# A change to a kernel

A Trainium2 kernel in Tile for eight cores. Each change is traced through the code before it is run; then its result is given, and at the end why.

## The inputs

From the reference program:

~~~python
kernel_name = 'mk_xattn_ffn_d1_seqx_r4_6b7252'
~~~

The reference program's inputs, by name, type and shape, before any split over the cores:

~~~text
x: bfloat16 [2, 512, 1024]
ctx_4096: bfloat16 [2, 1024, 1024]
L0_xattn_x1_scale: bfloat16 [1]
L0_xattn_x1_zp: bfloat16 [1]
L0_xattn_x2_scale: bfloat16 [1]
L0_xattn_x2_zp: bfloat16 [1]
L0_ffn_gate_w: bfloat16 [8, 1024]
L0_ffn_base_w: bfloat16 [1024, 1024]
L0_ffn_base_b: bfloat16 [1024]
L0_ffn_lora_A: bfloat16 [8, 16, 1024]
L0_ffn_lora_B: bfloat16 [8, 1024, 16]
~~~

## The kernel

This version passes the check below.

~~~python
from concourse import bass, mybir
from concourse.libnrt import PhysicalAddress, get_dma_mask_from_physical, logical_to_physical_core_id
from concourse.masks import make_identity
F32 = mybir.dt.float32
BF16 = mybir.dt.bfloat16
F16 = mybir.dt.float16
ALU = mybir.AluOpType
AF = mybir.ActivationFunctionType
ET = mybir.EngineType
P = 128
D = 1024
E = 8
R = 16
EPS = 1e-5
OFF = 1024.0
HALF = 512
Q = 256
AG = R + 1
QR = 32
CQ = (1, 0, 2, 3)
def input_shard_spec():
    return {
        "x": ("core_a", ("core_b", "hbm"), None),
        "ctx_4096": ("core_a", None, None),
        "L0_ffn_lora_B": (None, ("core_a", "core_b", "hbm"), None),
        "L0_ffn_lora_A": (("core_a", "core_b", "hbm"), None, None),
        "L0_ffn_gate_w": (("core_a", "core_b", "hbm"), None),
    }
def _phys(logical, arm):
    return logical_to_physical_core_id(logical % 128, arm.node_id_4, trn_type="TRN2")
def kernel(tc, ins, outs):
    nc = tc.nc
    out = outs[0][:, :, :].flatten_outer_dims()
    x = ins["x"][:, :, :].flatten_outer_dims()
    ctx = ins["ctx_4096"][:, :, :].flatten_outer_dims()
    W = ins["L0_ffn_base_w"][:, :]
    Bv = ins["L0_ffn_base_b"]
    A = ins["L0_ffn_lora_A"][:, :, :]
    LB, G = ins["L0_ffn_lora_B"][:, :, :], ins["L0_ffn_gate_w"][:, :]
    sc = [ins[f"L0_xattn_{n}"] for n in ("x1_scale", "x2_scale", "x2_zp", "x1_zp")]
    v, s, g, pe, sy = nc.vector, nc.scalar, nc.gpsimd, nc.tensor, nc.sync
    with (
        tc.sbuf_pool(name="const", bufs=1) as cp,
        tc.sbuf_pool(name="work", bufs=1) as wp,
        tc.psum_pool(name="pst", bufs=3) as pst,
        tc.psum_pool(name="psm", bufs=1) as psm,
    ):
        def col(nm, n=1, dt=F32):
            return cp.tile([P, n], dt, name=nm)
        eva = wp.tile([P, 8, 9, AG + 1], BF16, name="eva")
        ev = [wp.tile([P, 8, 8, QR], BF16, name=f"ev{q}") for q in range(4)]
        BT = wp.tile([P, 8, 1, P], BF16, name="BT")
        res = [wp.tile([P, 8, Q], BF16, name=f"res{q}") for q in range(4)]
        mine = [wp.tile([P, Q], BF16, name=f"mine{q}") for q in range(4)]
        srow = cp.tile([1, 4], BF16, name="srow")
        idh = cp.tile([P, P], F16, name="idh")
        W2 = 2 * QR
        wa = wp.tile([W2 + AG, D], BF16, name="wa")
        def load_scal(eng, i):
            eng.dma_start(srow[:, i : i + 1], sc[i][:].rearrange("(a b) -> a b", b=1))
        with tc.manual_schedule():
            for i in (0, 3):
                load_scal(g, i)
            g.dma_start(wa[W2 + R :, :], G)
            zt = cp.tile([P, HALF], BF16, name="zt")
            v.memset(zt[:], 0.0)
            bvt = wp.tile([P, D], BF16, name="bvt")
            v.memset(bvt[:], 0.0)
            g.dma_start(bvt[0:1], Bv[:].rearrange("(a b) -> a b", a=1))
            make_identity(nc, idh[:])
        with (
            tc.manual_schedule(),
            tc.collective(
                replica_groups=[list(range(8))],
                shared_outs=[t[:] for t in [eva, BT] + ev + res],
                sems=14,
            ) as cc,
        ):
            nhalf = col("nhalf")
            v.memset(nhalf[:], -0.5)
            R2 = cp.tile([P, P], BF16, name="R2")
            v.memset(R2[:], 0.0)
            ws = wp.tile([P, D], BF16, name="ws")
            v.memset(ws[2 * QR :], 0.0)
            onesm = cp.tile([P, P], BF16, name="onesm")
            v.memset(onesm[:], 1.0)
            sha = wp.tile([P, 9, QR + AG + 1], BF16, name="sha")
            v.memset(sha[:, :, QR + AG :], 0.0)
            xt = wp.tile([P, D], BF16, name="xt")
            cv = ctx.rearrange("(h p j) n -> p h j n", h=2, j=4)
            ct = [wp.tile([P, 2, D], BF16, name=f"ct{c}") for c in range(4)]
            lbt = wp.tile([P, E, R], BF16, name="lbt")
            def load_ctx(lo, hi):
                c, n = lo // 2048, hi - lo
                sy.dma_start(
                    ct[c][:].rearrange("p j n -> p (j n)")[:, lo % 2048 : lo % 2048 + n],
                    cv[:, c // 2].rearrange("p j n -> p (j n)")[:, lo % 4096 : lo % 4096 + n],
                )
            Wv = W.rearrange("(q r i) d -> q r i d", q=4, i=QR)
            def load_w(eng, dst, pair):
                pid = eng.partition_id()
                eng.dma_start(dst, Wv[pair : pair + 2, bass.ds(pid, 1)].rearrange("q r i d -> q (r i) d"))
            for h in range(2):
                sy.dma_start(xt[:, h * HALF : (h + 1) * HALF], x[:, h * HALF : (h + 1) * HALF])
            load_ctx(0, 1408)
            load_scal(sy, 1)
            load_scal(sy, 2)
            load_ctx(1408, 2048)
            load_ctx(2 * D, 3 * D)
            sy.dma_start(wa[W2 : W2 + R, :], A.rearrange("e r d -> (e r) d"))
            for j in range(3, 8):
                load_ctx(j * D, (j + 1) * D)
            warm = col("warm")
            s.activation(warm[:], zt[:, 0:1], AF.Sigmoid)
            onesc = col("onesc", 1, F16)
            v.memset(onesc[:], 1.0)
            onesr = cp.tile([1, P], BF16, name="onesr")
            v.memset(onesr[:], 1.0)
            wmean = cp.tile([P, 8, QR], BF16, name="wmean")
            v.memset(wmean[:], 0.0)
            v.memset(wa[0:1, 0:Q], 0.0)
            load_w(s, wa[0:W2], 0)
            sy.dma_start(lbt[:], LB.rearrange("e p r -> p e r"))
            load_w(sy, ws[0:W2], 2)
            idb = cp.tile([P, P], BF16, name="idb")
            dummy = psm.tile([P, HALF], F32, name="o1")
            def keep_warm(n):
                for _ in range(n):
                    pe.matmul(dummy[:], zt[:, 0:P], zt[:], start=True, stop=True)
            smt = psm.tile([P, HALF], F32, name="sm")
            scal = psm.tile([P, 8], F32, name="o0")
            keep_warm(7)
            pe.matmul(scal[:, 0:3], onesr[:], srow[:, 0:3], start=True, stop=True)
            st1 = cp.tile([P, 2, 6], F32, name="st1")
            for h in range(2):
                v.bn_stats(st1[:, h, :], xt[:, h * HALF : (h + 1) * HALF])
            mv1 = col("mv1", 2)
            v.bn_aggr(mv1[:], st1[:])
            rs = col("rs", 2)
            zo = col("zo", 2)
            sv = col("sv")
            rs1, z1o, rs2, z2o = rs[:, 0:1], zo[:, 0:1], rs[:, 1:2], zo[:, 1:2]
            rstd1 = col("rstd1")
            ve1 = col("ve1")
            nm1 = col("nm1")
            v.tensor_scalar(ve1[:], mv1[:, 1:2], EPS, None, op0=ALU.add)
            g.tensor_tensor(rstd1[:], ve1[:], nhalf[:], op=ALU.pow)
            v.reciprocal(rs[:], scal[:, 0:2])
            v.tensor_scalar(z2o, scal[:, 2:3], OFF, None, op0=ALU.add)
            v.tensor_copy(sv[:], scal[:, 0:1])
            keep_warm(1)
            v.tensor_scalar(nm1[:], mv1[:, 0:1], -1.0, None, op0=ALU.mult)
            rcs, cs0, hif, ff, cs = (col(nm) for nm in ("rcs", "cs0", "hif", "ff", "cs"))
            hib = col("hib", 1, BF16)
            L = cp.tile([P, P], BF16, name="L")
            v.tensor_mul(rcs[:], rs1, rs2)
            v.tensor_mul(cs0[:], sv[:], scal[:, 1:2])
            pe.matmul(smt[:, 0:1], onesr[:], srow[:, 3:4], start=True, stop=True)
            keep_warm(1)
            v.tensor_copy(hib[:], rcs[:])
            nz1 = col("nz1")
            q2 = [wp.tile([P, 2, D], F16, name=f"q2_{c}") for c in range(4)]
            def p1(eng, b, lo=0, hi=D):
                o_, i_ = q2[b // 2][:, b % 2, lo:hi], ct[b // 2][:, b % 2, lo:hi]
                if eng is s:
                    s.activation(o_, i_, AF.Identity, scale=rs2, bias=z2o)
                else:
                    eng.tensor_scalar(o_, i_, rs2, z2o, op0=ALU.mult, op1=ALU.add)
            y = [psm.tile([P, HALF], F32, name=f"y{h}") for h in range(2)]
            q1 = wp.tile([P, D], F16, name="q1")
            q1T = wp.tile([P, 2, 4, P], F16, name="q1T")
            def p2(b, lo=0, hi=D):
                o_ = q2[b // 2][:, b % 2, lo:hi]
                v.tensor_scalar(o_, o_, OFF, OFF + 255.0, op0=ALU.max, op1=ALU.min)
            def mm1(b, hs=(0, 1)):
                for h in hs:
                    pe.matmul(
                        y[h][:],
                        q1T[:, b // 4, b % 4, :],
                        q2[b // 2][:, b % 2, h * HALF : (h + 1) * HALF],
                        start=False,
                        stop=b == 7,
                    )
            a1 = col("a1")
            v.tensor_mul(a1[:], rstd1[:], rs1)
            v.tensor_scalar(z1o, smt[:, 0:1], OFF, None, op0=ALU.add)
            v.tensor_copy(hif[:], hib[:])
            nb1 = col("nb1")
            v.tensor_scalar(nb1[:], nm1[:], a1[:], z1o, op0=ALU.mult, op1=ALU.add)
            v.tensor_copy(idb[:], idh[:])
            p1(s, 0)
            p1(g, 1)
            shw = wp.tile([P, 3, 8, QR], BF16, name="shw")
            tpa = pst.tile([P, 8, W2 + AG + 1], BF16, name="tp")
            for k in range(8):
                pe.transpose(tpa[:, k, 0 : W2 + AG], wa[:, k * P : (k + 1) * P], idb[0 : W2 + AG, 0 : W2 + AG])
            lg = smt[:, P : P + E * R].rearrange("p (e r) -> p e r", r=R)
            rsum = scal[:, 4:5]
            wsum = smt[:, 272 : 272 + QR + AG]
            tpq = [pst.tile([P, 4, P], F16, name="tp") for _ in range(2)]
            def quant(eng, h):
                sl = slice(h * HALF, (h + 1) * HALF)
                eng.tensor_scalar(q1[:, sl], xt[:, sl], a1[:], nb1[:], op0=ALU.mult, op1=ALU.add)
            def clamp(h):
                sl = slice(h * HALF, (h + 1) * HALF)
                v.tensor_scalar(q1[:, sl], q1[:, sl], OFF, OFF + 255.0, op0=ALU.max, op1=ALU.min)
                for j in range(4):
                    pe.transpose(tpq[h][:, j, :], q1[:, bass.ds(h * HALF + j, P, step=4)], idh[:])
            quant(v, 0)
            v.tensor_mul(ff[:], cs0[:], hif[:])
            quant(g, 1)
            clamp(0)
            v.tensor_scalar(L[:], idb[:], hif[:], None, op0=ALU.mult)
            for h in range(2):
                sl = slice(h * HALF, (h + 1) * HALF)
                pe.matmul(y[h][:], L[:], xt[:, sl], start=True, stop=False)
            p1(g, 3)
            p1(s, 2, 0, HALF)
            s.copy(sha[:, 0:8, 0 : QR + AG], tpa[:, :, QR : W2 + AG])
            p1(s, 2, HALF, D)
            p2(0)
            def put_q1T(lo, hi):
                v.tensor_scalar(q1T[:, 0, lo:hi], tpq[0][:, lo:hi], z1o, ff[:], op0=ALU.subtract, op1=ALU.mult)
            v.scalar_tensor_tensor(nz1[:], z1o, -1.0, ff[:], op0=ALU.mult, op1=ALU.mult)
            put_q1T(0, 2)
            for k in range(8):
                pe.matmul(wsum, onesm[:], sha[:, k, 0 : QR + AG], start=k == 0, stop=k == 7)
            mm1(0)
            clamp(1)
            p2(1)
            mm1(1)
            p1(s, 4, 0, HALF + Q)
            put_q1T(2, 4)
            p2(2)
            def add_rsum(lo, hi):
                for k in range(lo, hi):
                    pe.matmul(rsum, q1T[:, k // 4, k % 4, :], onesc[:], start=k == 0, stop=k == 7)
            add_rsum(0, 4)
            mm1(2)
            wdiag = cp.tile([QR, QR], F32, name="wdiag")
            wcol = cp.tile([QR, 1], F32, name="wcol")
            v.scalar_tensor_tensor(
                wdiag[:], wsum[0:QR, 0:QR], 1.0, idb[0:QR, 0:QR], op0=ALU.mult, op1=ALU.mult, accum_out=wcol[:]
            )
            p2(3)
            mm1(3)
            s.activation(q1T[:, 1], tpq[1][:], AF.Identity, scale=ff[:], bias=nz1[:])
            s.copy(sha[:, 8, QR : QR + AG], wsum[:, QR:])
            v.tensor_copy(sha[0:QR, 8, QR + AG :], wcol[:])
            p1(g, 4, HALF + Q, D)
            def send(i, dst, src):
                return cc.remote_dma_broadcast_einops(
                    dst, src, remote_sem=cc.sems[i], repeat="R p k q -> S p R k q", local_sem=cc.sems[3]
                )
            p1(g, 5, HALF, D)
            p1(g, 6, HALF, D)
            inc = send(0, eva[:], sha[:, :, QR:])
            p1(g, 7, HALF + Q, D)
            p2(4)
            mm1(4)
            p1(v, 5, 0, HALF)
            add_rsum(4, 8)
            p1(s, 6, 0, HALF)
            for h in (1, 0):
                p2(5, h * HALF, (h + 1) * HALF)
                mm1(5, (h,))
            v.reciprocal(cs[:], hif[:])
            p1(v, 7, 0, HALF)
            p1(s, 7, HALF, HALF + Q)
            s.copy(shw[:, 0], tpa[:, :, 0:QR])
            ecs = col("ecs")
            s.activation(R2[0:1], onesr[:], AF.Identity, scale=hif[0:1])
            s.activation(ecs[:], hif[:], AF.Square, scale=EPS**0.5)
            for h in range(2):
                p2(6, h * HALF, (h + 1) * HALF)
                mm1(6, (h,))
            sbt = cp.tile([P, 1, P], BF16, name="sbt")
            tpt = pst.tile([P, P], BF16, name="tp")
            tpw = psm.tile([P, 2, 8, QR], BF16, name="o1")
            def turn_w():
                for c in range(2):
                    for k in range(8):
                        rows = slice(c * QR, (c + 1) * QR)
                        pe.transpose(tpw[:, c, k], ws[:, k * P : (k + 1) * P], idb[:, rows])
            mrx = col("mrx")
            v.tensor_mul(mrx[:], mv1[:, 0:1], hif[:])
            nz2o = col("nz2o")
            v.tensor_scalar(nz2o[:], z2o, -1.0, None, op0=ALU.mult)
            for h in range(2):
                p2(7, h * HALF, (h + 1) * HALF)
                mm1(7, (h,))
            ctr = col("ctr")
            v.tensor_scalar(ctr[:], rsum, nz2o[:], mrx[:], op0=ALU.mult, op1=ALU.subtract)
            pe.transpose(tpt[:], lbt[:].rearrange("p e r -> p (e r)"), idb[:])
            turn_w()
            inc += send(0, ev[0][:], sha[:, 0:8, 0:QR])
            cc.wait_inc(cc.sems[0], inc, acquire=[eva[:], ev[0][:]])
            inc = send(1, ev[1][:], shw[:, 0])
            xr = wp.tile([P, D], BF16, name="xr")
            ss = col("ss", 2)
            v.tensor_scalar(xr[:, 0:HALF], y[0][:], ctr[:], None, op0=ALU.add, op1=ALU.add, accum_out=ss[:, 0:1])
            s.activation(xr[:, HALF:], y[1][:], AF.Identity, bias=ctr[:], accum_out=ss[:, 1:2])
            g.tensor_tensor(
                wmean[0:QR],
                idb[0:QR, 0:QR].unsqueeze(1).broadcast_to([QR, 8, QR]),
                eva[0:QR, :, 8, AG:].broadcast_to([QR, 8, QR]),
                op=ALU.mult,
            )
            ncz = col("ncz")
            corr = col("corr")
            v.tensor_mul(ncz[:], nz2o[:], cs[:])
            v.tensor_scalar(sbt[:, 0], tpt[:], 2.0, None, op0=ALU.mult)
            v.tensor_copy(shw[:, 1], tpw[:, 0])
            inc += send(1, BT[:], sbt[:])
            cc.wait_inc(cc.sems[1], inc, acquire=[ev[1][:], BT[:]])
            nmean = col("nmean")
            v.tensor_scalar(nmean[:], ss[:, 0:1], ss[:, 1:2], -1.0 / D, op0=ALU.add, op1=ALU.mult)
            v.tensor_mul(corr[:], rsum, ncz[:])
            junk = wp.tile([P, D], BF16, name="junk")
            vv = col("vv")
            s.activation(junk[:], xr[:], AF.Square, scale=D**-0.5, accum_out=vv[:])
            inc = send(2, ev[2][:], shw[:, 1])
            xrT = wp.tile([P, 8, P], BF16, name="xrT")
            def turn(h):
                tpx = pst.tile([P, 4, P], BF16, name="tp")
                for k in range(4):
                    pe.transpose(tpx[:, k, :], xr[:, (h * 4 + k) * P : (h * 4 + k + 1) * P], idb[:])
                v.tensor_copy(xrT[:, h * 4 : h * 4 + 4], tpx[:])
            turn(0)
            turn(1)
            dmean = cp.tile([P, P], BF16, name="dmean")
            m2 = col("m2")
            g.tensor_mul(m2[:], nmean[:], nmean[:])
            g.tensor_scalar(dmean[:], idb[:], nmean[:], 0.0, op0=ALU.mult, op1=ALU.add)
            v.tensor_copy(shw[:, 2], tpw[:, 1])
            g.tensor_scalar(m2[:], m2[:], -1.0, ecs[:], op0=ALU.mult, op1=ALU.add)
            rstd = col("rstd")
            vs = col("vs")
            g.tensor_add(vs[:], vv[:], m2[:])
            g.tensor_tensor(rstd[:], vs[:], nhalf[:], op=ALU.pow)
            def add_bias(lo, hi):
                h, sl = lo // HALF, slice(lo % HALF, (hi - 1) % HALF + 1)
                pe.matmul(y[h][:, sl], R2[:], bvt[:, lo:hi], start=False, stop=True, skip_group_check=True)
            add_bias(0, HALF)
            add_bias(HALF, HALF + Q)
            x2b = wp.tile([P, D], F32, name="x2b")
            def put_x2b(lo, hi):
                h, sl = lo // HALF, slice(lo % HALF, (hi - 1) % HALF + 1)
                s.activation(x2b[:, lo:hi], y[h][:, sl], AF.Identity, scale=cs[:], bias=corr[:])
            mbs = cp.tile([P, P], BF16, name="mbs")
            mb = psm.tile([P, P], F32, name="o1")
            cc.wait_inc(cc.sems[2], inc, acquire=[ev[2][:]])
            inc = send(7, ev[3][:, :, 0:4], shw[:, 2, 0:4])
            put_x2b(Q, HALF)
            lgg = pst.tile([P, E], F32, name="tp")
            def gates(ks):
                for k in ks:
                    pe.matmul(
                        lgg[:], dmean[:] if k == 8 else xrT[:, k, :], eva[:, :, k, R : R + 1], start=k == 0, stop=k == 7
                    )
            def lows(ks):
                for k in ks:
                    pe.matmul(
                        lg, dmean[:] if k == 8 else xrT[:, k, :], eva[:, :, k, 0:R], start=k == 0, stop=k == 7
                    )
            gates(range(4))
            lows(range(4))
            gates((8, 4, 5, 6, 7))
            lows((8, 4))
            pe.matmul(mb[:], onesm[:], dmean[:], start=True, stop=True)
            lows((5, 6, 7))
            s.copy(mbs[:], mb[:])
            o = [psm.tile([P, Q], F32, name=nm) for nm in ("o0", "o1", "y0", "y1")]
            xnT = wp.tile([P, 8, P], BF16, name="xnT")
            def mm2(q, ks=range(8)):
                for k in ks:
                    pe.matmul(o[q][:], (xnT if q else xrT)[:, k, :], ev[q][:, :, k, :], start=k == 0, stop=False)
                if not q and ks[-1] == 7:
                    pe.matmul(o[q][:], mbs[:], wmean[:], start=False, stop=False)
            top = col("top", 8)
            v.max(top[:], lgg[:])
            gl = col("gl", E)
            v.tensor_scalar(gl[:], lgg[:], 2.0, None, op0=ALU.mult)
            wm = col("wm", E)
            v.tensor_tensor(wm[:], lgg[:], top[:, 1:2].broadcast_to([P, E]), op=ALU.is_ge)
            z = col("z", E)
            v.scalar_tensor_tensor(
                z[:], gl[:], top[:, 0:1], top[:, 1:2].broadcast_to([P, E]), op0=ALU.subtract, op1=ALU.subtract
            )
            lowm = cp.tile([P, E, R], BF16, name="lowm")
            v.tensor_mul(lowm[:], lg, wm[:].unsqueeze(2).broadcast_to([P, E, R]))
            mm2(0, range(5))
            def centre(eng, lo, hi):
                eng.tensor_tensor(
                    xnT[:, lo:hi], xrT[:, lo:hi], mbs[:].unsqueeze(1).broadcast_to([P, hi - lo, P]), op=ALU.add
                )
            centre(g, 4, 8)
            centre(v, 0, 3)
            tpl = pst.tile([P, P], BF16, name="tp")
            pe.transpose(tpl[:], lowm[:].rearrange("p e r -> p (e r)"), idb[:])
            sg = cp.tile([P, E, R], F16, name="sg")
            s.activation(sg[:], z[:].unsqueeze(2).broadcast_to([P, E, R]), AF.Sigmoid, scale=rstd[:])
            lowT = cp.tile([P, P], BF16, name="lowT")
            v.tensor_copy(lowT[:], tpl[:])
            mm2(0, (5,))
            put_x2b(0, Q)
            sgT = pst.tile([P, P], F16, name="tp")
            pe.transpose(sgT[:], sg[:].rearrange("p e r -> p (e r)"), idh[:])
            mm2(0, (6, 7))
            wlT = cp.tile([P, P], BF16, name="wlT")
            v.tensor_mul(wlT[:], lowT[:], sgT[:])
            centre(v, 3, 4)
            def finish(q):
                cl = slice(CQ[q] * Q, (CQ[q] + 1) * Q)
                pe.matmul(o[q][:].rearrange("p (r d) -> p r d", r=2), wlT[:], BT[:, 2 * CQ[q] : 2 * CQ[q] + 2, 0, :], start=False, stop=True)
                v.scalar_tensor_tensor(mine[q][:], o[q][:], rstd[:], x2b[:, cl], op0=ALU.mult, op1=ALU.add)
            def sem(q, r):
                if r >= 4:
                    return cc.sems[(4, 5, 6, 0)[q]]
                if q < 2 and r == 1:
                    return cc.sems[12 + q]
                return cc.sems[8 + q]
            def target(arm):
                me = arm.logical % 8
                dst = _phys(arm.logical - me, arm)
                return me, PhysicalAddress.from_phys(dst), get_dma_mask_from_physical(arm.pa.phys, dst)
            def result(arm, q):
                me, pa, mask = target(arm)
                cc.remote_dma(
                    res[q][:, me, :],
                    mine[q][:],
                    remote_sem=sem(q, me),
                    pid=pa.pnc,
                    routing_id=pa.rid,
                    dma_engine_mask=mask,
                    local_sem=cc.sems[3],
                )
            mm2(1, (0,))
            finish(0)
            for arm in tc.SwitchCoreId([ET.Pool]):
                if arm.logical % 8:
                    result(arm, 0)
            inc += send(7, ev[3][:, :, 4:8], shw[:, 2, 4:8])
            cc.wait_inc(cc.sems[7], inc, acquire=[ev[3][:]])
            mm2(1, (1, 2, 4, 5, 6, 7, 3))
            finish(1)
            add_bias(HALF + Q, D)
            put_x2b(HALF, D)
            for q in (2, 3):
                mm2(q)
                finish(q)
            outv = out.rearrange("(r p) f -> p r f", p=P)
            sources = [sha[:], shw[:], sbt[:]] + [m[:] for m in mine]
            for arm in tc.SwitchCoreId([ET.Pool, ET.SP, ET.Activation]):
                me = arm.logical % 8
                base = arm.logical - me
                if me:
                    for q in (1, 2, 3):
                        result(arm, q)
                    cc.wait_inc(
                        cc.sems[3],
                        7 * g.remote_dma_broadcast_local_sem_inc + 4 * target(arm)[2].bit_count(),
                        acquire_for_writing=sources,
                        block_collective=True,
                    )
                else:
                    bits = [0] + [
                        get_dma_mask_from_physical(_phys(base + r, arm), arm.pa.phys).bit_count()
                        for r in range(1, 8)
                    ]
                    def store(eng, q, lo, hi):
                        src = res[q][:, lo:hi] if lo else mine[q][:].unsqueeze(1)
                        if lo:
                            cc.wait_inc(sem(q, lo), sum(bits[lo:hi]), acquire=[src])
                        eng.dma_start(outv[:, lo:hi, CQ[q] * Q : (CQ[q] + 1) * Q], src)
                    for eng, q, lo, hi in (
                        (g, 0, 0, 1),
                        (g, 0, 1, 2),
                        (g, 1, 0, 1),
                        (sy, 0, 2, 4),
                        (g, 1, 1, 2),
                        (sy, 0, 4, 8),
                        (s, 1, 2, 4),
                        (sy, 1, 4, 8),
                        (g, 2, 0, 1),
                        (g, 3, 0, 1),
                        (sy, 2, 1, 4),
                        (sy, 2, 4, 8),
                        (sy, 3, 1, 4),
                        (sy, 3, 4, 8),
                    ):
                        store(eng, q, lo, hi)
                    cc.wait_inc(
                        cc.sems[3],
                        7 * g.remote_dma_broadcast_local_sem_inc,
                        acquire_for_writing=sources[:3],
                        block_collective=True,
                    )
~~~

## The check

Each version is built for the chip and then run in the instruction-level simulator with its race detector on. The run must end, and the outputs must be finite and agree with the reference within bounds. A version can fail by a data race, a semaphore race, a deadlock, NaN or inf, wrong values, a read of memory that it has not written, or a refusal by the build. The simulator fills memory that was never written with NaN and refuses most reads of bytes that still belong to an earlier tile. Tile gives a tile its slot at its first write; tiles of one tag take their slots in the order in which the code first writes them, while other ready work may be reordered; a deadlock over slots is found when the kernel is built.

## Change 1, to the kernel above

~~~diff
--- before.py
+++ after.py
@@ -102,10 +102,10 @@
                 eng.dma_start(dst, Wv[pair : pair + 2, bass.ds(pid, 1)].rearrange("q r i d -> q (r i) d"))
             for h in range(2):
                 sy.dma_start(xt[:, h * HALF : (h + 1) * HALF], x[:, h * HALF : (h + 1) * HALF])
-            load_ctx(0, 1408)
+            load_ctx(0, 1440)
             load_scal(sy, 1)
             load_scal(sy, 2)
-            load_ctx(1408, 2048)
+            load_ctx(1440, 2048)
             load_ctx(2 * D, 3 * D)
             sy.dma_start(wa[W2 : W2 + R, :], A.rearrange("e r d -> (e r) d"))
             for j in range(3, 8):
@@ -142,20 +142,20 @@
             rs1, z1o, rs2, z2o = rs[:, 0:1], zo[:, 0:1], rs[:, 1:2], zo[:, 1:2]
             rstd1 = col("rstd1")
             ve1 = col("ve1")
-            nm1 = col("nm1")
             v.tensor_scalar(ve1[:], mv1[:, 1:2], EPS, None, op0=ALU.add)
             g.tensor_tensor(rstd1[:], ve1[:], nhalf[:], op=ALU.pow)
             v.reciprocal(rs[:], scal[:, 0:2])
             v.tensor_scalar(z2o, scal[:, 2:3], OFF, None, op0=ALU.add)
             v.tensor_copy(sv[:], scal[:, 0:1])
+            pe.matmul(smt[:, 0:1], onesr[:], srow[:, 3:4], start=True, stop=True)
             keep_warm(1)
-            v.tensor_scalar(nm1[:], mv1[:, 0:1], -1.0, None, op0=ALU.mult)
+            nrs = col("nrs")
+            v.scalar_tensor_tensor(nrs[:], mv1[:, 0:1], -1.0, rs1, op0=ALU.mult, op1=ALU.mult)
             rcs, cs0, hif, ff, cs = (col(nm) for nm in ("rcs", "cs0", "hif", "ff", "cs"))
             hib = col("hib", 1, BF16)
             L = cp.tile([P, P], BF16, name="L")
             v.tensor_mul(rcs[:], rs1, rs2)
             v.tensor_mul(cs0[:], sv[:], scal[:, 1:2])
-            pe.matmul(smt[:, 0:1], onesr[:], srow[:, 3:4], start=True, stop=True)
             keep_warm(1)
             v.tensor_copy(hib[:], rcs[:])
             nz1 = col("nz1")
@@ -181,13 +181,11 @@
                         start=False,
                         stop=b == 7,
                     )
+            v.tensor_scalar(z1o, smt[:, 0:1], OFF, None, op0=ALU.add)
             a1 = col("a1")
             v.tensor_mul(a1[:], rstd1[:], rs1)
-            v.tensor_scalar(z1o, smt[:, 0:1], OFF, None, op0=ALU.add)
-            v.tensor_copy(hif[:], hib[:])
             nb1 = col("nb1")
-            v.tensor_scalar(nb1[:], nm1[:], a1[:], z1o, op0=ALU.mult, op1=ALU.add)
-            v.tensor_copy(idb[:], idh[:])
+            v.scalar_tensor_tensor(nb1[:], nrs[:], rstd1[:], z1o, op0=ALU.mult, op1=ALU.add)
             p1(s, 0)
             p1(g, 1)
             shw = wp.tile([P, 3, 8, QR], BF16, name="shw")
@@ -207,6 +205,8 @@
                 for j in range(4):
                     pe.transpose(tpq[h][:, j, :], q1[:, bass.ds(h * HALF + j, P, step=4)], idh[:])
             quant(v, 0)
+            v.tensor_copy(hif[:], hib[:])
+            v.tensor_copy(idb[:], idh[:])
             v.tensor_mul(ff[:], cs0[:], hif[:])
             quant(g, 1)
             clamp(0)
~~~

### Trace

1. The hunks in order.
   - Hunk 1: `load_ctx(0, 1408)` and `load_ctx(1408, 2048)` become 1440 splits, touching `ct[0]` and the sync queue.
   - Hunk 2: `nm1` is dropped and `nrs` added (a [P,1] F32 const tile). The matmul into `smt[:, 0:1]` (PSUM tag `sm`) moves above one `keep_warm(1)`.
   - Hunk 3: the `z1o` write moves above `a1`. `nb1` is now formed from `nrs` and `rstd1`. The copies into `hif` and `idb` leave this place.
   - Hunk 4: `hif` and `idb` are written after `quant(v, 0)`.
   - No semaphore, wait or pool tag count changes.

2. Hunk 1, by numbers. The first call gives c = 0, n = 1440, columns 0..1440 of `ct[0]` and of `cv[:, 0]`. The second gives lo = 1440, c = 0, n = 608, columns 1440..2048. Together they make 2048 with no gap or overlap. `p1(s, 0)` reads flat columns 0..1024, inside the first piece; `p1(g, 1)` reads 1024..2048, which spans both, as it did with 1408. Tile's tracked writes cover both, so this hunk is sound.

3. The moved matmul. `pe.matmul(smt[:, 0:1], onesr[:], srow[:, 3:4], start=True, stop=True)` needs `onesr`, written by `v.memset(onesr[:], 1.0)` earlier, and `srow[:, 3:4]`, loaded by `load_scal(g, i)` with i = 3 in the first block. Does its start flag clear another open group in that bank? The Trainium skill's PSUM page states that a first matmul clears the bits of its whole bank over the quadrants written. `wsum` and `lg` share the `sm` tile but start later, and `scal` is tag `o0`, another bank. No group is open there at the new position.

4. The new name `nrs`. Its writer is `v.scalar_tensor_tensor(nrs[:], mv1[:, 0:1], -1.0, rs1, ...)`. `mv1` comes from `bn_aggr`, and `rs1` is `rs[:, 0:1]`, written by `v.reciprocal(rs[:], scal[:, 0:2])` above. All operands are SBUF [P,1] on the Vector engine, so there is no two-PSUM-input question. The value is -mean·rs1.

5. The new `nb1`: `nrs*rstd1 + z1o` = -mean·rs1·rstd1 + z1o. The old form was `nm1*a1 + z1o` with a1 = rstd1·rs1, which is the same value up to rounding. `z1o` is written just above from `smt[:, 0:1]`, after the matmul; `rstd1` by the GpSimd `pow` earlier. A search for leftover `nm1` reads finds none: only the old `nb1` line used it.

6. `hif`. New order: `quant(v, 0)`, the `hif` copy, the `idb` copy, then `v.tensor_mul(ff[:], cs0[:], hif[:])`. Are there readers between the old and new places? `p1(s, 0)` and `p1(g, 1)` read `rs2` and `z2o`; `quant` reads `a1`, `nb1`, `xt`. None reads `hif`. The later readers `ff`, `L`, `cs`, `R2`, `ecs` and `mrx` all follow the new line.

7. `idb`. Who reads it between the old place, just before `p1(s, 0)`, and the new one, after `quant(v, 0)`? Between them stands, unchanged:
   `tpa = pst.tile(...)`, then `for k in range(8): pe.transpose(tpa[:, k, 0 : W2 + AG], wa[:, k * P : (k + 1) * P], idb[0 : W2 + AG, 0 : W2 + AG])`.
   W2 + AG = 64 + 17 = 81, so k = 0, a middle k = 4 and k = 7 each read `idb[0:81, 0:81]`.

8. Does anything write `idb` before that loop? `idb = cp.tile([P, P], BF16, name="idb")` only names the tile. `make_identity(nc, idh[:])` writes `idh`, a different F16 tile. The only write of `idb` in the kernel is `v.tensor_copy(idb[:], idh[:])`, now after the loop in code order. Could the dependency tracking turn it round? Dependencies follow the traced order: a read with no earlier write has no producer to wait for, and the later copy becomes a write-after-read behind the eight transposes. So the transposes cannot receive the copied identity. Moreover the tile gets its slot at first write, and at these reads it has not had one.

9. Consequence: all eight transposes use an identity operand that was never written. `tpa` would feed `sha` and `shw[:, 0]`, and through them the gate, low-rank and weight paths on every core. NaN downstream would be a later symptom of the same read. The other `idb` readers (among them `L`, `wdiag`, `tpt`, `turn_w`) come after the new copy.

10. Weighing: the split, the matmul move and the `nrs` algebra close. The `idb` read before its only write is certain on every schedule and comes first, ahead of any NaN or wrong value. The forecast is a failure by a read of memory not yet written.

Verdict before the run: it reads memory that it has not written, or goes out of bounds (chance of passing: 3 in 100).

### Result

The version read memory that it had not written, or went out of bounds.

~~~text
concourse.bass_interp.WorkerFailure: Worker process crashed during simulation: 1 (exit code 1), 2 (exit code 1), 3 (exit code 1), 4 (exit code 1), 6 (exit code 1), 7 (exit code 1), 8 (exit code 1)
Worker 1 raised RuntimeError: Attempt to read data for sbuf tensor idb_188 (id: 40) accessed memory that's uninitialized
(The other workers' errors are in this exception's `raised`, and on stderr.)
~~~

## Trying a fix

Steps 7 to 9 of the trace found this fault: the message names `idb_188`, the tile `idb`, read while uninitialized, and the eight `pe.transpose` calls into `tpa` read `idb[0:81, 0:81]` before its only write. A repair must put `v.tensor_copy(idb[:], idh[:])` ahead of that loop; `hif` may stay late.

~~~diff
--- before.py
+++ after.py
@@ -187,4 +187,5 @@
             nb1 = col("nb1")
             v.scalar_tensor_tensor(nb1[:], nrs[:], rstd1[:], z1o, op0=ALU.mult, op1=ALU.add)
+            v.tensor_copy(idb[:], idh[:])
             p1(s, 0)
             p1(g, 1)
@@ -207,5 +208,4 @@
             quant(v, 0)
             v.tensor_copy(hif[:], hib[:])
-            v.tensor_copy(idb[:], idh[:])
             v.tensor_mul(ff[:], cs0[:], hif[:])
             quant(g, 1)
~~~

With the copy back before the loop, every reader of `idb` follows its write, and `hif` is still written before `ff` and `L`. No tile, slot or semaphore count changes. What remains is the rest of the change: the 1440 split, the earlier matmul into `smt[:, 0:1]`, and the new rounding of `nb1`, which could move a few quantized values near a tie. Those risks look small against the bounds, so a pass is likely. Chance of passing: 90 in 100.

The patched version passed the check.

The run confirms that the copy into `idb` ahead of the transposes cures the fault, and that the 1440 split, the earlier matmul and the new `nb1` pass with it; no hunk was tested alone, and the patched version was not run on a chip. It adds no order beyond the need. It gives up the late place of the `idb` copy, which again stands before `quant(v, 0)`; directly ahead of the transpose loop would also do.

## Why change 1 failed

The rule comes from the code and the message: a read must follow, in code order, the write by its own core that is to supply its bytes, because dependencies are taken in that order. Before the change the copy stood ahead of the loop. On a chip the values would be at risk as well: the transposes would take whatever bytes lay there as their identity, and `tpa` feeds `sha` and `shw`.

The trace in hindsight. The forecast was right. Steps 7 and 8 decided it, and what they say of the order of reads and write holds. The result settles that this read is met before any NaN or wrong value is reported. The closing remark of step 8 on the slot is not confirmed by the message: the build went through, and the simulation refused the read as uninitialized. The patched version passed with the split, the moved matmul, the `nrs` algebra and the late `hif` copy in place, so no second fault was hidden behind the first in this check.

To carry over. When the single write of a constant tile is moved later, list every read of that tile between the old and new places, including unchanged lines outside the diff, such as a transpose's identity operand.
